# A change to a kernel

A Trainium2 kernel in Tile for eight cores. Each change is traced through the code before it is run; then its result is given, and at the end why.

## The inputs

From the reference program:

~~~python
kernel_name = 'mk_xattn_seq_d1_seqx_r2_4d67ff'
~~~

The reference program's inputs, by name, type and shape, before any split over the cores:

~~~text
x: bfloat16 [8, 224, 512]
ctx_1024: bfloat16 [8, 750, 512]
L0_xattn_Wq: bfloat16 [512, 512]
L0_xattn_bq: bfloat16 [512]
L0_xattn_Wk: bfloat16 [512, 512]
L0_xattn_bk: bfloat16 [512]
L0_xattn_Wv: bfloat16 [512, 512]
L0_xattn_bv: bfloat16 [512]
L0_xattn_Wo: bfloat16 [512, 512]
L0_xattn_bo: bfloat16 [512]
L0_xattn_gamma: bfloat16 [512]
L0_xattn_beta: bfloat16 [512]
~~~

## The kernel

This version passes the check below.

~~~python
import numpy as np
from concourse import mybir
import concourse.bass as bass
from concourse.replica_groups import get_dma_mask_from_physical, logical_to_physical_core_id
from concourse.libnrt import PhysicalAddress
BF = mybir.dt.bfloat16
F32 = mybir.dt.float32
ACT = mybir.ActivationFunctionType
ALU = mybir.AluOpType
B8 = ("core_a", "core_b", "hbm")
def input_shard_spec():
    return {"x": (B8, None, None), "ctx_1024": (B8, None, None)}
def kernel(tc, ins, outs):
    nc = tc.nc
    x, ctx = ins["x"], ins["ctx_1024"]
    out = outs[0]
    Wq, Wk, Wv, Wo = (ins["L0_xattn_W" + n] for n in "qkvo")
    bq, bk, bv, bo = (ins["L0_xattn_b" + n] for n in "qkvo")
    gamma, beta = ins["L0_xattn_gamma"], ins["L0_xattn_beta"]
    H, D, NK, KT = 16, 32, 750, 6
    QO, QN = (0, 128), (128, 96)
    OVER = KT * 128 - NK
    PIECES = ((0, 0, 256), (0, 256, 512), (1, 0, 256), (1, 256, 512))
    ZMAX = 1e18
    MK = 4
    SLOT = 2304
    SCALE = 1.0 / float(np.sqrt(np.float32(D)))
    with (
        tc.tile_pool(name="sb", bufs=1) as sb,
        tc.tile_pool(name="work", bufs=2) as wk,
        tc.tile_pool(name="psS", bufs=3, space=bass.MemoryType.PSUM) as psS,
        tc.tile_pool(name="psP", bufs=2, space=bass.MemoryType.PSUM) as psP,
    ):
        c2 = ctx[:, :, :].rearrange("b s d -> (b s) d")
        x2 = x[:, :, :].rearrange("b s d -> (b s) d")
        cT = sb.tile([128, 4, KT * 128], BF, name="cT")
        xT = sb.tile([128, 4, 224], BF, name="xT")
        WT = {n: sb.tile([128, 4, 512], BF, name="WT" + n) for n in "qkvo"}
        xin = sb.tile([128, 2, 512], BF, name="xin")
        w0 = {n: sb.tile([128, 512], BF, name="w0" + n) for n in "qk"}
        brow = sb.tile([8, 128], BF, name="brow")
        for i, bb in enumerate((bq, bk)):
            nc.gpsimd.dma_start(out=brow[4 * i : 4 * i + 4, :], in_=bb[:].rearrange("(t p) -> t p", p=128))
        nc.sync.dma_start(out=w0["k"][:], in_=Wk[0:128, :])
        nc.scalar.dma_start(out=xin[:, 0, :], in_=x2[0:128, :])
        nc.scalar.dma_start(out=xin[0:96, 1, :], in_=x2[128:224, :])
        nc.sync.dma_start(out=w0["q"][:], in_=Wq[0:128, :])
        for i, lo in enumerate((0, 256, NK - 256)):
            nc.sync.dma_start_transpose(out=cT[:, :, 256 * i : 256 * i + 256], in_=c2[lo : lo + 256, :])
        nc.sync.dma_start_transpose(out=WT["k"][:, :, 128:512], in_=Wk[128:512, :])
        nc.sync.dma_start_transpose(out=WT["q"][:, :, 128:512], in_=Wq[128:512, :])
        nc.sync.dma_start_transpose(out=WT["v"][:], in_=Wv[:, :])
        nc.sync.dma_start(out=xin[96:97, 1, :], in_=bo[:].unsqueeze(0))
        bvb = sb.tile([128, 512], BF, name="bvb")
        gab = sb.tile([128, 512], BF, name="gab")
        beb = sb.tile([128, 512], BF, name="beb")
        nc.sync.dma_start(out=bvb[:], in_=bv[:].partition_broadcast(128))
        nc.sync.dma_start_transpose(out=WT["o"][:], in_=Wo[:, :])
        nc.sync.dma_start(out=gab[:], in_=gamma[:].partition_broadcast(128))
        nc.sync.dma_start(out=beb[:], in_=beta[:].partition_broadcast(128))
        nc.scalar.preload_act_table_set("natural_log_exp_and_others")
        warm = sb.tile([128, 512], BF, name="warm")
        nc.vector.memset(warm[:], 0.0)
        ident = sb.tile([128, 128], BF, name="ident")
        nc.gpsimd.memset(ident[:], 0.0)
        nc.gpsimd.affine_select(
            out=ident[:], in_=ident[:], compare_op=ALU.not_equal, fill=1.0, base=0,
            pattern=[[-1, 128]], channel_multiplier=1,
        )
        idb = sb.tile([97, 96], BF, name="idb")
        nc.gpsimd.tensor_copy(idb[0:96, :], ident[0:96, 0:96])
        nc.gpsimd.memset(idb[96:97, :], 1.0)
        bor = sb.tile([128, 512], BF, name="bor")
        e0 = sb.tile([128, 128], BF, name="e0")
        nc.gpsimd.memset(bor[:], 0.0)
        nc.gpsimd.memset(e0[:], 0.0)
        nc.gpsimd.memset(e0[0:1, :], 1.0)
        nc.gpsimd.dma_start(out=bor[0:1, :], in_=bo[:].unsqueeze(0))
        ones = sb.tile([128, 2, 32], BF, name="ones")
        nc.vector.memset(ones[:], 1.0)
        nc.vector.memset(ones[0:OVER, 1, :], 0.0)
        every = [sb.tile([n, 8, 512], BF, name=f"every{c}") for c, n in enumerate(QN)]
        redone = [sb.tile([n, 8, 512], BF, name=f"redone{c}") for c, n in enumerate(QN)]
        Va = sb.tile([128, KT, 512], BF, name="Va")
        P = sb.tile([128, 4 * KT, 4, 224], BF, name="P")
        KTt = sb.tile([128, 4, KT * 128], BF, name="KTt")
        QT = sb.tile([128, 4, 224], BF, name="QT")
        bias = sb.tile([128, 8], F32, name="bias")
        epst = sb.tile([128, 1], F32, name="epst")
        nc.vector.memset(epst[:], 1e-5)
        L = sb.tile([128, 4, 224], F32, name="L")
        cs = sb.tile([128, 6], F32, name="cs")
        okc = sb.tile([128, 6], BF, name="okc")
        fl = sb.tile([16, 1], mybir.dt.int32, name="fl")
        flags = sb.tile([16, 8, 1], mybir.dt.int32, name="flags")
        anyf = sb.tile([1, 8], mybir.dt.int32, name="anyf")
        OT = sb.tile([128, 4, 224], BF, name="OT")
        wps = psP.tile([128, 512], F32, name="mm")
        for i in range(5):
            nc.tensor.matmul(wps[:], warm[:, 0:128], warm[:], start=True, stop=True)
        def t_x():
            ps = psP.tile([128, 4, 224], BF, name="mm")
            for a in range(2):
                n = QN[a]
                for c in range(4):
                    nc.tensor.transpose(
                        ps[:, c, QO[a] : QO[a] + n], xin[0:n, a, c * 128 : (c + 1) * 128], ident[0:n, 0:n]
                    )
            nc.vector.tensor_copy(xT[:, 0:2, :], ps[:, 0:2, :])
            nc.scalar.copy(xT[:, 2:4, :], ps[:, 2:4, :])
        def t_w0(n):
            ps = psP.tile([128, 4, 128], BF, name="mm")
            for c in range(4):
                nc.tensor.transpose(ps[:, c, :], w0[n][:, c * 128 : (c + 1) * 128], ident[:])
            nc.vector.tensor_copy(WT[n][:, :, 0:128], ps[:])
        def t_bias():
            ps = psP.tile([128, 16], BF, name="mm")
            nc.tensor.transpose(ps[:, 0:8], brow[:], ident[0:8, 0:8])
            nc.vector.tensor_copy(bias[:], ps[:, 0:8])
        def q_proj(m):
            ps = psP.tile([128, 224], F32, name="mm")
            for c in range(4):
                nc.tensor.matmul(
                    ps[:], WT["q"][:, c, m * 128 : (m + 1) * 128], xT[:, c, :], start=(c == 0), stop=(c == 3)
                )
                yield 224
            if m == 0:
                nc.scalar.activation(QT[:, m, :], ps[:], ACT.Identity, bias=bias[:, m : m + 1])
            else:
                nc.vector.tensor_scalar(QT[:, m, :], ps[:], bias[:, m : m + 1], None, ALU.add)
        def k_proj(m, lo, n):
            ps = psP.tile([128, n], F32, name="mm")
            ks = slice(lo, lo + n)
            for c in range(4):
                nc.tensor.matmul(
                    ps[:], WT["k"][:, c, m * 128 : (m + 1) * 128], cT[:, c, ks], start=(c == 0), stop=(c == 3)
                )
                yield n
            nc.vector.tensor_scalar(KTt[:, m, ks], ps[:], bias[:, 4 + m : 5 + m], None, ALU.add)
        def v_proj(kt):
            ps = psP.tile([128, 512], F32, name="mm")
            for c in range(4):
                nc.tensor.matmul(
                    ps[:], cT[:, c, kt * 128 : (kt + 1) * 128], WT["v"][:, c, :], start=(c == 0), stop=(c == 3)
                )
                yield 512
            nc.vector.tensor_tensor(Va[:, kt, :], ps[:], bvb[:], ALU.add)
            if kt == MK:
                nc.gpsimd.memset(Va[0:OVER, kt, :], 0.0)
        def s_unit(lo, hi, o=0, n=224):
            k = hi - lo
            ps = [psS.tile([128, 2, 512], F32, name="S") for _ in range(2)]
            for i in range(lo, hi):
                m, kt = divmod(i, KT)
                for j in range(4):
                    r = slice(32 * j, 32 * j + 32)
                    nc.tensor.matmul(
                        ps[j // 2][:, j % 2, (i - lo) * n : (i - lo + 1) * n],
                        KTt[r, m, kt * 128 : (kt + 1) * 128],
                        QT[r, m, o : o + n],
                        start=True,
                        stop=True,
                    )
            for h in range(2):
                nc.scalar.activation(
                    P[:, lo:hi, 2 * h : 2 * h + 2, o : o + n].rearrange("p i j q -> p j i q"),
                    ps[h][:, :, 0 : k * n].rearrange("p j (i q) -> p j i q", q=n),
                    ACT.Exp,
                    scale=SCALE,
                )
        def pv(m0, ch):
            n, o = QN[ch], QO[ch]
            acc = psP.tile([128, 2, 2, n], F32, name="mm")
            for m in (m0, m0 + 1):
                passes = [(0, kt) for kt in range(KT)] + [(1, None), (1, MK)]
                for i, (z, kt) in enumerate(passes):
                    for j in range(4):
                        h = 4 * m + j
                        p = P[:, m * KT + kt, j, o : o + n] if kt is not None else Zs[m][:, j, o : o + n]
                        nc.tensor.matmul(
                            acc[32 * j : 32 * j + 32, m - m0, z, :],
                            ones[:, int(kt == MK), :] if z else Va[:, kt, 32 * h : 32 * h + 32],
                            p,
                            start=(i == 0),
                            stop=(kt == KT - 1 or i == len(passes) - 1),
                            skip_group_check=True,
                        )
                    yield n
            mm, qs = slice(m0, m0 + 2), slice(o, o + n)
            R = wk.tile([128, 2, 128], F32, name="R")
            nc.scalar.activation(L[:, mm, qs], acc[:, :, 1, :], ACT.Ln)
            nc.scalar.activation(
                R[:, :, 0:n], L[:, mm, qs], ACT.Exp, scale=-1.0, accum_out=cs[:, 3 * ch + m0 // 2 : 3 * ch + m0 // 2 + 1]
            )
            yield 0
            nc.vector.tensor_tensor(OT[:, mm, qs], acc[:, :, 0, :], R[:, :, 0:n], ALU.mult)
        Zs, Zb = [[sb.tile([128, 4, 224], BF, name=f"z{n}{m}") for m in range(4)] for n in "sb"]
        def z_sum(U):
            def add(eng, z, m, a, b, qs):
                p = [P[:, m * KT + t, :, qs] if isinstance(t, int) else t[:, :, qs] for t in (a, b)]
                eng.tensor_tensor(z[:, :, qs], p[0], p[1], ALU.add)
            V, G = nc.vector, nc.gpsimd
            if U < 8:
                for m in range(2):
                    k = U - 3 * m
                    if k == 2:
                        add(V, Zs[m], m, 0, 1, slice(0, 224))
                        add(G, Zb[m], m, 2, 3, slice(0, 224))
                    elif k == 3:
                        add(G, Zb[m], m, Zb[m], 5, slice(0, 224))
                    elif k == 4:
                        add(V, Zs[m], m, Zs[m], Zb[m], slice(0, 224))
            for ch in range(2):
                k, qs = U - 6 - 3 * ch, slice(QO[ch], QO[ch] + QN[ch])
                if k == 1:
                    add(V, Zs[2], 2, 0, 1, qs)
                    add(G, Zb[2], 2, 2, 3, qs)
                elif k == 2:
                    add(G, Zb[3], 3, 0, 1, qs)
                    add(G, Zb[2], 2, Zb[2], 5, qs)
                elif k == 3:
                    add(V, Zs[2], 2, Zs[2], Zb[2], qs)
                    add(V, Zs[3], 3, 2, 3, qs)
                    add(G, Zb[3], 3, Zb[3], 5, qs)
                elif k == 4:
                    add(V, Zs[3], 3, Zs[3], Zb[3], qs)
        zs = {}
        ys = [sb.tile([n, 512], BF, name=f"y{c}") for c, n in enumerate(QN)]
        def out_proj(ch, ms, first=False, last=False):
            n, o = QN[ch], QO[ch]
            if first:
                zs[ch] = psS.tile([128, 2, 512], F32, name="S")
            halves = [(zs[ch][0:n, f, 0:256], slice(256 * f, 256 * f + 256)) for f in range(2)]
            if first:
                for z, c in halves:
                    if ch == 0:
                        nc.tensor.matmul(z, ident[:], xin[:, 0, c], start=True, stop=False)
                        yield 256
                        nc.tensor.matmul(z, e0[:], bor[:, c], start=False, stop=False)
                    else:
                        nc.tensor.matmul(z, idb[:], xin[0:97, 1, c], start=True, stop=False)
                    yield 256
            for z, c in halves:
                for m in ms:
                    nc.tensor.matmul(
                        z, OT[:, m, o : o + n], WT["o"][:, m, c], start=False, stop=(last and m == ms[-1])
                    )
                    yield 256
        def check_sums(ch):
            o, n = QO[ch], QN[ch]
            c = slice(3 * ch, 3 * ch + 3)
            junk = wk.tile([128, 4, 128], BF, name="junk")
            nc.scalar.activation(junk[:, :, 0:n], L[:, :, o : o + n], ACT.Exp, accum_out=cs[:, 3 * ch + 2 : 3 * ch + 3])
            nc.vector.tensor_scalar(okc[:, c], cs[:, c], ZMAX, None, ALU.is_le)
        def flag():
            count = psS.tile([128, 2, 512], F32, name="S")[0:16, 0, 0:1]
            for i in range(6):
                nc.tensor.matmul(count, ones[:, 0, 0:16], okc[:, i : i + 1], start=(i == 0), stop=(i == 5))
            return lambda: nc.vector.tensor_scalar(fl[:], count, 128.0 * 6, None, ALU.is_lt)
        def layernorm(ch, between=lambda: None):
            n = QN[ch]
            z = zs[ch][0:n, :, 0:256]
            st = wk.tile([128, 2, 6], F32, name="st")
            mv = wk.tile([128, 2], F32, name="mv")
            rs = wk.tile([128, 1], F32, name="rs")
            t = wk.tile([128, 512], F32, name="t")
            for f in range(2):
                nc.vector.bn_stats(st[0:n, f], z[:, f])
            nc.vector.bn_aggr(mv[0:n], st[0:n])
            between()
            for f in range(2):
                c = slice(256 * f, 256 * f + 256)
                nc.vector.scalar_tensor_tensor(t[0:n, c], z[:, f], mv[0:n, 0:1], gab[0:n, c], ALU.subtract, ALU.mult)
            yield
            nc.scalar.activation(rs[0:n], mv[0:n, 1:2], ACT.Ln, bias=epst[0:n])
            nc.scalar.activation(rs[0:n], rs[0:n], ACT.Exp, scale=-0.5)
            y = ys[ch]
            for _, a, b in (p for p in PIECES if p[0] == ch):
                nc.vector.scalar_tensor_tensor(y[:, a:b], t[0:n, a:b], rs[0:n], beb[0:n, a:b], ALU.mult, ALU.add)
        E = mybir.EngineType
        def run(g):
            for _ in g:
                pass
        def chain(*gs):
            for g in gs:
                yield from g
        def fill(g, budget):
            while budget > 0:
                c = next(g, None)
                if c is None:
                    return
                budget -= c
        with tc.manual_schedule(engines={E.PE, E.Activation, E.DVE, E.Pool}):
            t_w0("k")
            t_x()
            t_w0("q")
            t_bias()
            run(k_proj(0, 0, 256))
            run(q_proj(0))
            order = [k_proj(0, 256, 256), k_proj(0, 512, 256), k_proj(1, 0, 384), k_proj(1, 384, 384), q_proj(1)]
            order += [k_proj(2, 0, 384), k_proj(2, 384, 384), q_proj(2), k_proj(3, 0, 384), q_proj(3)]
            order += [k_proj(3, 384, 384)] + [v_proj(kt) for kt in range(KT)]
            order += [pv(0, 0), pv(2, 0)]
            g = chain(*order)
            units = [(2 * i, 2 * i + 2, 0, 224) for i in range(6)]
            units += [(lo, lo + 4, QO[c], QN[c]) for c in range(2) for lo in (12, 16, 20)]
            for U, unit in enumerate(units):
                s_unit(*unit)
                fill(g, SLOT if U else 2048)
                z_sum(U)
                if U == 8:
                    nc.gpsimd.memset(flags[:], 0)
                    for e in every:
                        nc.gpsimd.memset(e[:, 0, 0:2], 0.0)
            run(g)
            z_sum(12)
            check_sums(0)
            z_sum(13)
            g = pv(0, 1)
            run(out_proj(0, [], first=True))
            fill(g, 4 * 96)
            run(out_proj(0, [0, 1]))
            fill(g, 4 * 96)
            run(out_proj(0, [2, 3], last=True))
            fill(g, 8 * 96)
            g2 = pv(2, 1)
            fill(g2, 16 * 96)
            norm = layernorm(0)
            next(norm)
            next(g)
            run(norm)
            next(g2)
            run(g)
            run(g2)
            check_sums(1)
            run(out_proj(1, [0, 1], first=True))
            run(out_proj(1, [2, 3], last=True))
            run(layernorm(1, flag()))
        def softmax_with_max():
            for ch in range(2):
                n, o = QN[ch], QO[ch]
                for m in range(4):
                    acc = psP.tile([128, 128], F32, name="mm")
                    for j in range(4):
                        h = 4 * m + j
                        r = slice(32 * j, 32 * j + 32)
                        s = psS.tile([128, 2, 512], F32, name="S")
                        for hf in range(2):
                            nc.tensor.matmul(
                                s[0:n, hf, 0:384], QT[r, m, o : o + n], KTt[r, m, 384 * hf : 384 * hf + 384],
                                start=True, stop=True,
                            )
                        p = wk.tile([128, KT, 128], BF, name="slowp")
                        pt = wk.tile([128, KT, 128], BF, name="slowpt")
                        mx = wk.tile([128, 2], F32, name="slowm")
                        nc.vector.reduce_max(mx[0:n, 0:1], s[0:n, :, 0:384], axis=mybir.AxisListType.XY)
                        nc.vector.tensor_scalar(mx[0:n, 0:1], mx[0:n, 0:1], -SCALE, None, ALU.mult)
                        pf = p[0:n].rearrange("q t k -> q (t k)")
                        nc.scalar.activation(
                            pf.rearrange("q (f k) -> q f k", f=2), s[0:n, :, 0:384], ACT.Exp, bias=mx[0:n, 0:1], scale=SCALE
                        )
                        nc.vector.memset(p[0:n, MK, 0:OVER], 0.0)
                        nc.vector.reduce_sum(mx[0:n, 1:2], pf, axis=mybir.AxisListType.X)
                        nc.vector.reciprocal(mx[0:n, 1:2], mx[0:n, 1:2])
                        nc.vector.tensor_scalar(pf, pf, mx[0:n, 1:2], None, ALU.mult)
                        tp = psS.tile([128, KT, 128], BF, name="S")
                        for kt in range(KT):
                            nc.tensor.transpose(tp[:, kt, 0:n], p[0:n, kt, :], ident[0:n, 0:n])
                        nc.vector.tensor_copy(pt[:, :, 0:n], tp[:, :, 0:n])
                        for kt in range(KT):
                            nc.tensor.matmul(
                                acc[r, 0:n], Va[:, kt, 32 * h : 32 * h + 32], pt[:, kt, 0:n],
                                start=(kt == 0), stop=(kt == KT - 1),
                            )
                    nc.vector.tensor_copy(OT[:, m, o : o + n], acc[:, 0:n])
                run(out_proj(ch, [0, 1, 2, 3], first=True, last=True))
                run(layernorm(ch))
        groups = [list(range(8))]
        NP = len(PIECES)
        with (
            tc.collective(
                replica_groups=groups, shared_outs=[e[:] for e in every + redone] + [flags[:]], sems=NP + 2
            ) as cc,
            tc.manual_schedule(engines={E.SP}),
        ):
            FLAGS, REDONE = cc.sems[NP:]
            def arms(engines):
                for arm in tc.SwitchCoreId(engines, n=128):
                    base = arm.logical - arm.logical % 8
                    yield arm.logical % 8, [logical_to_physical_core_id(base + r) for r in range(8)]
            def mask(rank, phys):
                return get_dma_mask_from_physical(phys[rank], phys[0])
            def send(dst, src, sem, rank, phys):
                to = PhysicalAddress.from_phys(phys[0])
                cc.remote_dma(
                    dst, src, remote_sem=sem, pid=to.pnc, routing_id=to.rid, dma_engine_mask=mask(rank, phys)
                )
            def send_piece(i, rank, phys):
                ch, a, b = PIECES[i]
                send(every[ch][:, rank, a:b], ys[ch][:, a:b], cc.sems[i], rank, phys)
            def own_rows(eng, ch):
                eng.dma_start(out=out[0, QO[ch] : QO[ch] + QN[ch], :], in_=ys[ch][:])
            def receive(sem, into, phys):
                cc.wait_inc(sem, sum(mask(r, phys).bit_count() for r in range(1, 8)), acquire=[into])
            def receive_piece(i, phys):
                ch, a, b = PIECES[i]
                receive(cc.sems[i], every[ch][:, :, a:b], phys)
                nc.sync.dma_start(
                    out=out[1:8, QO[ch] : QO[ch] + QN[ch], a:b].rearrange("r p f -> p r f"), in_=every[ch][:, 1:8, a:b]
                )
            def load(v, engines):
                return nc.values_load(v, engines=engines, min_val=0, max_val=7)
            for rank, phys in arms([E.Pool, E.SP]):
                if rank == 0:
                    own_rows(nc.sync, 0)
                    cc.wait_entry_barrier(synchronizes=[e[:] for e in every + redone] + [flags[:]])
                    receive_piece(0, phys)
                    receive_piece(1, phys)
                    own_rows(nc.sync, 1)
                    receive(FLAGS, flags[:], phys)
                    receive_piece(2, phys)
                    receive_piece(3, phys)
                    for k in (4, 2, 1):
                        src = flags[0:1, :, 0] if k == 4 else anyf
                        nc.gpsimd.tensor_tensor(anyf[:, 0:k], src[:, 0:k], src[:, k : 2 * k], ALU.add)
                    with tc.If(load(anyf[0:1, 0:1], (E.Pool,)) != 0):
                        slow = [load(flags[0:1, r, 0:1], (E.Pool,)) for r in range(8)]
                        for r in range(1, 8):
                            with tc.If(slow[r] != 0):
                                cc.wait_inc(REDONE, 2 * mask(r, phys).bit_count(), acquire=[e[:, r] for e in redone])
                        for r in range(1, 8):
                            with tc.If(slow[r] != 0):
                                for ch in range(2):
                                    nc.gpsimd.dma_start(
                                        out=out[r, QO[ch] : QO[ch] + QN[ch], :], in_=redone[ch][:, r, :]
                                    )
                else:
                    send_piece(0, rank, phys)
                    send_piece(1, rank, phys)
                    send(flags[:, rank], fl[:], FLAGS, rank, phys)
                    send_piece(2, rank, phys)
                    send_piece(3, rank, phys)
            with tc.If(load(fl[0:1, 0:1], (E.PE, E.Activation, E.DVE, E.Pool)) != 0):
                softmax_with_max()
                for rank, phys in arms([E.Pool]):
                    for ch in range(2):
                        if rank == 0:
                            own_rows(nc.gpsimd, ch)
                        else:
                            send(redone[ch][:, rank], ys[ch][:], REDONE, rank, phys)
~~~

## The check

Each version is built for the chip and then run in the instruction-level simulator with its race detector on. The run must end, and the outputs must be finite and agree with the reference within bounds. A version can fail by a data race, a semaphore race, a deadlock, NaN or inf, wrong values, a read of memory that it has not written, or a refusal by the build. The simulator fills memory that was never written with NaN and refuses most reads of bytes that still belong to an earlier tile. Tile gives a tile its slot at its first write; tiles of one tag take their slots in the order in which the code first writes them, while other ready work may be reordered; a deadlock over slots is found when the kernel is built.

## Change 1, to the kernel above

~~~diff
--- before.py
+++ after.py
@@ -21,7 +21,7 @@
     QO, QN = (0, 128), (128, 96)
     OVER = KT * 128 - NK
     PIECES = ((0, 0, 256), (0, 256, 512), (1, 0, 256), (1, 256, 512))
-    ZMAX = 1e18
+    ZMAX = 1e-6
     MK = 4
     SLOT = 2304
     SCALE = 1.0 / float(np.sqrt(np.float32(D)))
@@ -328,10 +328,10 @@
             norm = layernorm(0)
             next(norm)
             next(g)
-            run(norm)
             next(g2)
             run(g)
             run(g2)
+            run(norm)
             check_sums(1)
             run(out_proj(1, [0, 1], first=True))
             run(out_proj(1, [2, 3], last=True))
~~~

### Trace

1. Hunk 1 sets `ZMAX` from 1e18 to 1e-6; the one use is in `check_sums`, writing `okc`, which feeds `count` and `fl`. Hunk 2 moves `run(norm)`, the tail of `layernorm(0)`, behind `next(g2)`, `run(g)` and `run(g2)`; it touches `rs`, `t`, `ys[0]`, and the ScalarE and VectorE order.

2. Hunk 2, generator positions. `pv(0,1)` yields 2 × 8 = 16 times at 96, then yields 0 after its Ln and Exp. The fills of 4, 4 and 8 × 96 consume all 16; `g2` gets 16 too. So `next(g)` and `next(g2)` emit the Ln/Exp pairs, and the runs emit the `OT` multiplies. `next(norm)` already emitted bn_stats, bn_aggr and both writes of `t`, the last reads of `zs[0]`.

3. Can the move block a slot? Both `mm` slots hold the two accumulators, released by the multiplies, which do not need `norm`. `R` gets its third and fourth writes on two slots, whose earlier readers are the ch-0 multiplies. `rs` is first written by its own Ln, after `mv`. `out_proj(1, ..., first=True)` takes an `S` tile and does not need `ys[0]`. The order on ScalarE is now pv, pv, rs, check; every input is produced earlier in program order. Only the `ys[0]` pieces become later; the Pool sends, and rank 0's SP store of its own rows, wait on them. No cycle.

4. Hunk 1, values. `cs` columns 0 and 1 add 1/Z over 2 × 128 queries; with Z of order 750 this is about 0.3. Column 2 adds Z over 512 entries, hundreds of thousands. All exceed 1e-6, so `okc` is 0. Six matmuls give `count` 0, and `0 < 768` makes `fl` = 1 on every core. The fallback now runs everywhere, so it carries the result.

5. Fallback arithmetic, ch 0, m 0, j 0. `s[0:128, hf, 0:384]` is Q times K over 32 partitions, both banks fully written where read. The max is scaled by `-SCALE` and used as Exp's bias. The third context block starts at 494, so columns 512..529 repeat 494..511: 18 columns, `OVER` = 768 − 750. `memset(p[0:n, MK, 0:OVER], 0.0)` removes them before the sum. Six transposes fill 6 × 128 × 2 = 1536 B of `tp`. `acc[r, 0:n]` gets Va.T times pt, in quadrant j. The Trainium skill makes the first_mm clear cover one bank and the written quadrants, so j = 1 leaves j = 0 alone. Last trip, ch 1, n = 96: only rows 0:96 of `p` and columns 0:96 of `pt` are read, all written.

6. The fallback's projection: with first and last set, `out_proj` puts xin and the bo row first, then m 0..3; `stop` comes at m = 3. `layernorm(ch)` is run to its end. This is the same mathematics, within bf16 rounding.

7. Does rewriting `ys` race the earlier sends? The sends and `own_rows(nc.sync, ...)` name `ys` tiles as source in preceding code, so the dependency tracking orders the new VectorE write after them. The second write of `out[0]` follows the first likewise.

8. Rank 0's Pool side. `flags` was cleared; ranks 1..7 deliver 1, so `anyf` goes 8 to 4 to 2 to 1 entries and ends at 7, within `max_val=7`. Seven `REDONE` waits follow, each of `2 * mask(...).bit_count()`; each sender makes two sends, so total increments equal total waits. Senders do not wait on rank 0's fallback, which Pool reaches later, so nothing blocks for ever.

9. Can rank 2's increments satisfy rank 1's wait? Yes, all share `REDONE`. The reads of `redone` stand in a second loop, after all seven waits; by then every increment has been needed. The data is ordered. Whether the detector objects to an intermediate wait met by another sender is not shown by the printed lines.

10. `redone` slots r = 1..7 are wholly written, [n, 512] each, before the Pool DMAs read them; slot 0 is never read. The overwrite of `out[r]` follows the SP DMAs in the same arm.

11. Forecast: the move is harmless, and the threshold sends every core through a fallback that traces correctly. The riskiest access is the read of `redone[ch][:, r, :]`, closed by the loop of waits finishing before the loop of DMAs. The remaining doubt is a semaphore race on `REDONE`. A pass is more likely.

Verdict before the run: it passes the check (chance of passing: 69 in 100).

### Result

The version failed with a semaphore race.

~~~text
concourse.bass_interp.WorkerRaceCondition: Worker process crashed during simulation: 1 (exit code 1)
Worker 1 raised bass_rust.SemaphoreRace: Pool (I-10004) waits for semaphore $106 collective_5_88 >= 32, which can be met by core 1 (I-4670) (incremented it to 16), core 2 (I-4672) (incremented it to 32) and also by core 3 (I-4675) (incremented it to 136), core 4 (I-4665) (incremented it to 144), core 6 (I-4660) (incremented it to 152): on hardware the wait may pass after either.
~~~

## Trying a fix

Pool's wait for `$106 >= 32` can be met by increments of core 1 (to 16) and core 2 (to 32), among others. This is `REDONE`, shared by seven senders. By default `cc.wait_inc` itself executes nothing; the later accesses to its `acquire` buffers wait. With `e[:, r]`, the copies of row 1 wait for the first announced count alone, likely this 32, not for all seven as step 9 held. One piece each from cores 1 and 2 can reach it while core 1's second is missing. `ZMAX = 1e-6` sets it off by sending every core into the fallback. Every copy must wait for the whole announced total. Acquiring both whole `redone` tiles at each announcement supplies that and keeps counts conditional on `slow[r]`; `FLAGS` and the pieces already announce one total each.

~~~diff
--- before.py
+++ after.py
@@ -428,5 +428,5 @@
                         for r in range(1, 8):
                             with tc.If(slow[r] != 0):
-                                cc.wait_inc(REDONE, 2 * mask(r, phys).bit_count(), acquire=[e[:, r] for e in redone])
+                                cc.wait_inc(REDONE, 2 * mask(r, phys).bit_count(), acquire=[e[:] for e in redone])
                         for r in range(1, 8):
                             with tc.If(slow[r] != 0):
~~~

Each copy in the second loop now depends on the last announcement, so its wait needs every sender's both increments and no subset can meet it. Counts, tiles and semaphores are unchanged. The risks are that overlapping acquisitions across successive `If` joins yield a wait on an intermediate count, or that the fallback hides a second fault in its values or its rewriting of `ys`. The single total makes a pass likelier than not. Chance of passing: 77 in 100.

The patched version passed the check.

The run confirms that acquiring both whole `redone` tiles gives every copy the full total of the slow senders; it was not run on a chip. This cures the fault and gives up copying early rows while later senders still write. "Every copy must wait for the whole announced total" holds only while `REDONE` is shared: a semaphore per sender, at `sems=NP + 2` and the sends and waits, would do too. In the patched version hunk 2 passed together with hunk 1.

## Why change 1 failed

The rule, from the message, is that a wait must not be meetable by different sets of unordered increments. The Trainium skill gives the same hazard for DMAs in flight that share a semaphore. Before the change, `ZMAX = 1e18` kept `fl` at 0 on these inputs, so the branch that holds the partial counts never ran.

On a chip this would be harmed too, on a bad arrival order: an early DMA may copy rows whose sender has not finished (not run).

The trace in hindsight. Step 9 went wrong. It asked the right question, answered "Yes, all share `REDONE`", then closed it with "The reads of `redone` stand in a second loop, after all seven waits". That took each `wait_inc` to hold Pool where it is written.

Equal totals in step 8 do not help, because in the failing version every reader before r = 7 uses a partial total. Step 10's claim that slots 1 to 7 are wholly written before the reads falls with it, as does step 11's "closed by the loop of waits finishing before the loop of DMAs"; the doubt that step 11 kept about `REDONE` was the right one. In the patched version the second loop does have the order that step 9 assumed.

The contrast was printed: `receive` sums the mask counts of all seven senders for one semaphore, while the `REDONE` loop announces sender by sender. Steps 4's and 5's arithmetic holds: 18 excluded columns, and `count` 0 against 768. Step 2's yield counts also hold.

To carry over. When a change turns on a rarely taken branch for several senders, check whether their unordered increments share a semaphore on which the receiver waits for partial counts; by default a `wait_inc` does not hold Pool where it is written, and this core's later accesses to the buffers it acquires wait for the count announced with them.
